# Semaphore and wait placement in a raw-Bass pipelined embedding, retention-attention and MoE block kernel: token-id loading, row gather, LayerNorm and top-2 waits, and use of the shared PSUM bank by the output transpose

A Trainium2 kernel in raw Bass, reviewed for correctness before it was run.

## The reference

~~~python
import numpy as np
import jax
import jax.numpy as jnp
def _softmax(x, axis=-1):
    return jax.nn.softmax(x, axis=axis)
def _gelu(x):
    return jax.nn.gelu(x, approximate=True)
def _silu(x):
    return jax.nn.silu(x)
def _sigmoid(x):
    return jax.nn.sigmoid(x)
def _layernorm(x, axis=-1, eps=1e-05):
    m = jnp.mean(x, axis=axis, keepdims=True)
    v = jnp.var(x, axis=axis, keepdims=True)
    return (x - m) / jnp.sqrt(v + eps)
def _scatter_add(tgt, idx, src, axis=0):
    return tgt.at[idx].add(src)
def _segment_sum(src, seg, n):
    return jax.ops.segment_sum(src, seg, n)
kernel_name = 'mk_lm_tower_d1_tok_ids512_r4_8cd2f6'
def setup_inputs(seed: int=0):
    np.random.seed(seed)
    _w = jnp.asarray
    def _rec_inputs():
        import jax
        import jax.numpy as jnp
        _rk = jax.random.key(seed)
        x = jax.random.randint(jax.random.fold_in(_rk, 1), (32, 256), 0, 1250, jnp.int32)
        return x
    x = _rec_inputs()
    def _L0_tok_setup():
        import jax, jax.numpy as jnp
        import numpy as np
        import math
        D_MODEL = 128
        MAX_LEN = 1250
        def _make_pe(max_len=MAX_LEN, d_model=D_MODEL):
            position = np.arange(max_len, dtype=np.float32)[:, None]
            div_term = np.exp(np.arange(0, d_model, 2, dtype=np.float32) * -(math.log(10000.0) / d_model))
            pe = np.zeros((max_len, d_model), dtype=np.float32)
            pe[:, 0::2] = np.sin(position * div_term)
            pe[:, 1::2] = np.cos(position * div_term)
            return jnp.asarray(pe)
        key = jax.random.key(seed)
        k1, _ = jax.random.split(key)
        delta_t = jax.random.randint(k1, (64, 1024), 0, MAX_LEN, dtype=jnp.int64 if jax.config.read('jax_enable_x64') else jnp.int32)
        pe = _make_pe()
        return {'delta_t': delta_t, 'pe': pe}
    _L0_tok_all = _L0_tok_setup()
    _L0_tok_in = {k: v for k, v in _L0_tok_all.items() if k in ('pe',)}
    del _L0_tok_all
    def _L0_attn_setup():
        import jax, jax.numpy as jnp
        import numpy as np
        B, S, D_IN = (8, 512, 128)
        H = 128
        GAMMA = 0.984375
        CHUNK = 2
        COUNTER = 1
        def _decay_matrix(s, gamma):
            i = jnp.arange(s)
            diff = i[:, None] - i[None, :]
            mask = diff >= 0
            Dm = jnp.where(mask, jnp.float32(gamma) ** jnp.where(mask, diff, 0).astype(jnp.float32), 0.0)
            Dm = Dm / jnp.sqrt(Dm.sum(-1))
            return Dm
        key = jax.random.key(seed)
        k1, k2 = jax.random.split(key, 2)
        x = jax.random.normal(k1, (B, S, D_IN), dtype=jnp.float32)
        W = jax.random.normal(k2, (D_IN, 3 * H), dtype=jnp.float32) * 0.02
        b = jnp.zeros((3 * H,), dtype=jnp.float32)
        return {'x': x, 'W': W, 'b': b}
    _L0_attn_all = _L0_attn_setup()
    _L0_attn_in = {k: v for k, v in _L0_attn_all.items() if k in ('W', 'b')}
    del _L0_attn_all
    def _L0_ffn_setup():
        import jax, jax.numpy as jnp
        import numpy as np
        K = 2
        key = jax.random.key(seed)
        ks = jax.random.split(key, 6)
        B, T, d, E, dff = (2, 512, 128, 8, 512)
        x = jax.random.normal(ks[0], (B, T, d), dtype=jnp.float32)
        Wg = jax.random.normal(ks[1], (d, E), dtype=jnp.float32) * 0.02
        W1 = jax.random.normal(ks[2], (E, d, dff), dtype=jnp.float32) * 0.02
        b1 = jnp.zeros((E, dff), dtype=jnp.float32)
        W2 = jax.random.normal(ks[3], (E, dff, d), dtype=jnp.float32) * 0.02
        b2 = jnp.zeros((E, d), dtype=jnp.float32)
        return {'x': x, 'Wg': Wg, 'W1': W1, 'b1': b1, 'W2': W2, 'b2': b2}
    _L0_ffn_all = _L0_ffn_setup()
    _L0_ffn_in = {k: v for k, v in _L0_ffn_all.items() if k in ('Wg', 'W1', 'b1', 'W2', 'b2')}
    del _L0_ffn_all
    return {'x': x, 'L0_tok_pe': _L0_tok_in['pe'], 'L0_attn_W': _L0_attn_in['W'], 'L0_attn_b': _L0_attn_in['b'], 'L0_ffn_Wg': _L0_ffn_in['Wg'], 'L0_ffn_W1': _L0_ffn_in['W1'], 'L0_ffn_b1': _L0_ffn_in['b1'], 'L0_ffn_W2': _L0_ffn_in['W2'], 'L0_ffn_b2': _L0_ffn_in['b2']}
def reference(x, L0_tok_pe, L0_attn_W, L0_attn_b, L0_ffn_Wg, L0_ffn_W1, L0_ffn_b1, L0_ffn_W2, L0_ffn_b2):
    import jax
    import jax.numpy as jnp
    def _L0_tok_ref(delta_t, pe):
        import jax, jax.numpy as jnp
        import numpy as np
        import math
        D_MODEL = 128
        MAX_LEN = 1250
        def _make_pe(max_len=MAX_LEN, d_model=D_MODEL):
            position = np.arange(max_len, dtype=np.float32)[:, None]
            div_term = np.exp(np.arange(0, d_model, 2, dtype=np.float32) * -(math.log(10000.0) / d_model))
            pe = np.zeros((max_len, d_model), dtype=np.float32)
            pe[:, 0::2] = np.sin(position * div_term)
            pe[:, 1::2] = np.cos(position * div_term)
            return jnp.asarray(pe)
        return pe[delta_t]
    def _L0_attn_ref(x, W, b):
        import jax, jax.numpy as jnp
        import numpy as np
        B, S, D_IN = (8, 512, 128)
        H = 128
        GAMMA = 0.984375
        CHUNK = 2
        COUNTER = 1
        def _decay_matrix(s, gamma):
            i = jnp.arange(s)
            diff = i[:, None] - i[None, :]
            mask = diff >= 0
            Dm = jnp.where(mask, jnp.float32(gamma) ** jnp.where(mask, diff, 0).astype(jnp.float32), 0.0)
            Dm = Dm / jnp.sqrt(Dm.sum(-1))
            return Dm
        Bv, s, d = x.shape
        h = W.shape[1] // 3
        Dm = _decay_matrix(s, GAMMA)
        Dsub = jax.lax.dynamic_slice(Dm, (COUNTER, COUNTER), (CHUNK, CHUNK))
        nc = s // CHUNK
        gc = jnp.float32(GAMMA) ** CHUNK
        gv = jnp.float32(GAMMA) ** (CHUNK - 1 - COUNTER)
        gq = jnp.float32(GAMMA) ** (COUNTER + 1)
        inv_sqrt_h = 1.0 / jnp.sqrt(jnp.float32(h))
        qkv = x @ W + b
        qkv = qkv.reshape(Bv, nc, CHUNK, 3 * h).transpose(1, 0, 2, 3)
        def step(state, qkv_t):
            q, k, v = jnp.split(qkv_t, 3, axis=-1)
            s_new = state * gc + jnp.einsum('bch,bcm->bhm', k, v * gv)
            att = jnp.einsum('bch,bdh->bcd', q, k) * inv_sqrt_h * Dsub
            denom = jnp.maximum(jnp.abs(att.sum(axis=1)), 1.0)
            att = att / denom[:, None, :]
            out = jnp.einsum('bcd,bdh->bch', att, v) + jnp.einsum('bch,bhm->bcm', q, state) * gq
            return (s_new, out)
        state0 = jnp.zeros((Bv, h, h), dtype=x.dtype)
        _, outs = jax.lax.scan(step, state0, qkv)
        return outs.transpose(1, 0, 2, 3).reshape(Bv, s, h)
    def _L0_ffn_ref(x, Wg, W1, b1, W2, b2):
        import jax, jax.numpy as jnp
        import numpy as np
        K = 2
        logits = jnp.einsum('btd,de->bte', x, Wg)
        probs = jax.nn.softmax(logits, axis=-1)
        top_p, _top_i = jax.lax.top_k(probs, K)
        top_p = top_p / jnp.sum(top_p, axis=-1, keepdims=True)
        b2_sum = jnp.sum(b2, axis=0)
        out = jnp.zeros_like(x)
        for i in range(K):
            w_in = x * top_p[..., i:i + 1]
            h = jax.nn.gelu(jnp.einsum('btd,edf->ebtf', w_in, W1) + b1[:, None, None, :], approximate=False)
            out = out + jnp.einsum('ebtf,efd->btd', h, W2) + b2_sum
        return out
    h = _L0_tok_ref(x, L0_tok_pe)
    h = h + _L0_attn_ref(_layernorm(h, axis=-1), L0_attn_W, L0_attn_b)
    h = h + _L0_ffn_ref(_layernorm(h, axis=-1), L0_ffn_Wg, L0_ffn_W1, L0_ffn_b1, L0_ffn_W2, L0_ffn_b2)
    return h
_drawn_inputs = setup_inputs
def setup_inputs(seed=0):
    import zlib
    import numpy as np
    out = dict(_drawn_inputs(seed))
    spreads = {'L0_attn_b': (0.0, 0.1), 'L0_ffn_b1': (0.0, 0.1), 'L0_ffn_b2': (0.0, 0.1)}
    factors = {}
    for name, (base, spread) in spreads.items():
        noise = np.random.default_rng([zlib.crc32(name.encode()), seed]).standard_normal(out[name].shape)
        drawn = base * np.exp(spread * noise) if base else spread * noise
        out[name] = jnp.asarray(drawn.astype(out[name].dtype))
    for name, factor in factors.items():
        out[name] = (out[name] * factor).astype(out[name].dtype)
    return out
~~~

## The kernel before

This version failed with a semaphore race:

~~~text
SemaphoreRace: SP (I-63) increments semaphore 114:ids_in from 16 to 32 and is not ordered after Pool (I-157)'s wait for it >= 16, which can be met by SP (I-52) (incremented it to 16) and also by this update: on hardware the wait may pass after either.
~~~

~~~python
from contextlib import ExitStack
import numpy as np
import concourse.bass as bass
from concourse import mybir
F32 = mybir.dt.float32
F32R = mybir.dt.float32r
I32 = mybir.dt.int32
ALU = mybir.AluOpType
ACT = mybir.ActivationFunctionType
AX_X = mybir.AxisListType.X
P = 128
D = 128
SEQ = 256
BLK = 512
TILES = BLK // P
SEQS = BLK // SEQ
EXPERTS = 8
CHUNKS = 32
TOPK = 2
GAMMA = 0.984375
EPS = 1e-5
LAG = 4
ZBUFS = 4
SCORE_W = 3 * P
POOL_AT = {"rstd1": 1, "rstd2": 18, "exp": 24, "gather": (10, 11, 12, 13)}
DVE_AT = {"stats1": 0, "moments1": 1, "norm1": 3, "xa_lo": 5, "out": 9, "v": 10, "att0": 12, "att1": 13,
          "att2": 14, "h_mid": 16, "stats2": 17, "moments2": 18, "norm2": 20, "x_lo": 22, "top": 24, "gate": 26}
ACT_AT = {"yT": 3, "xa_hi": 4, "q": 7, "k": 8, "x_hi": 21}
PE_AT = {"xaT": 5, "q": 7, "k": 8, "yT": 9, "v": 10, "scores0": 11, "scores1": 12, "attended": 16, "xT": 22,
         "logits": 24}
ROW_B1, ROW_BQKV, ROW_B2 = 0, CHUNKS, CHUNKS + 3
ROWS = ROW_B2 + EXPERTS
def attention_factors():
    chunk = np.arange(P) // 2
    gap = chunk[None, :] - chunk[:, None]
    diag = np.where(gap > 0, GAMMA ** (2.0 * np.maximum(gap, 0)), 0.0)
    off = GAMMA ** (2.0 * (gap + P // 2))
    between = np.concatenate([diag, off, diag], axis=1)
    norm = [np.sqrt(sum(GAMMA ** k for k in range(i + 1))) for i in range(3)]
    within = np.zeros((P, P))
    for s in range(P):
        for c in range(2):
            t = 2 * (s // 2) + c
            if t >= s:
                within[s, t] = GAMMA ** (t - s) / norm[1 + s % 2] / np.sqrt(float(D))
    return between.astype(np.float32), within.astype(np.float32)
def build(nc, tok, pe, w_qkv, b_qkv, w_gate, w1, b1, w2, b2, between_d, within_d, ident_d, out, gate_d):
    blocks = tok.shape[0] * tok.shape[1] // BLK
    tok_v = tok.rearrange("b (t p) -> p (b t)", p=P)
    out_v = out.rearrange("b (t p) d -> p (b t) d", p=P)
    ctx = ExitStack()
    with ctx:
        ctx.enter_context(nc.allow_non_contiguous_dma(reason="token ids and gate weights: 4-byte elements"))
        def sb(name, shape, dt=F32):
            return ctx.enter_context(nc.sbuf_tensor(name, shape, dt))
        def sem(name):
            return ctx.enter_context(nc.semaphore(name))
        w1_raw = sb("w1_raw", [P, CHUNKS, P])
        w1_hi = sb("w1_hi", [P, CHUNKS, P], F32R)
        w1_lo = sb("w1_lo", [P, CHUNKS, P], F32R)
        w2_sb = sb("w2_sb", [P, CHUNKS, D])
        wa_raw = sb("wa_raw", [P, 3 * D + EXPERTS])
        wa_hi = sb("wa_hi", [P, 3 * D + EXPERTS], F32R)
        wa_lo = sb("wa_lo", [P, 3 * D + EXPERTS], F32R)
        between = sb("between", [P, SCORE_W])
        within = sb("within", [P, P])
        ident = sb("ident", [P, P])
        rows = sb("rows", [ROWS, P])
        cols = sb("cols", [P, ROWS])
        b2_sum = sb("b2_sum", [P, 1])
        b2_twice = sb("b2_twice", [P, 1])
        bv = sb("bv", [P, D])
        minus_half = sb("minus_half", [P, TILES])
        eps = sb("eps", [P, TILES])
        euler = sb("euler", [P, TILES, TOPK])
        ids = sb("ids", [P, blocks * TILES], I32)
        ids_now = sb("ids_now", [P, TILES], I32)
        h_tok = sb("h_tok", [P, 2, TILES, D])
        stats = sb("stats", [P, TILES, 6])
        mean_var = sb("mean_var", [P, TILES, 2])
        var_eps = sb("var_eps", [P, TILES])
        rstd = sb("rstd", [P, TILES])
        xn = sb("xn", [P, TILES, D])
        xa_hi = sb("xa_hi", [P, BLK], F32R)
        xa_lo = sb("xa_lo", [P, BLK], F32R)
        qT = sb("qT", [P, BLK])
        kT = sb("kT", [P, BLK])
        v_sb = sb("v_sb", [P, TILES, D])
        att_in = sb("att_in", [P, TILES, P])
        att = sb("att", [P, SEQS, SCORE_W])
        att_sum = sb("att_sum", [P, TILES])
        att_abs = sb("att_abs", [P, TILES])
        att_den = sb("att_den", [P, TILES])
        att_rden = sb("att_rden", [P, TILES])
        h_mid = sb("h_mid", [P, 2, TILES, D])
        x_hi = sb("x_hi", [P, 2, BLK], F32R)
        x_lo = sb("x_lo", [P, 2, BLK], F32R)
        top = sb("top", [P, TILES, 8])
        top_rel = sb("top_rel", [P, TILES, TOPK])
        top_exp = sb("top_exp", [P, TILES, TOPK])
        top_sum = sb("top_sum", [P, TILES])
        top_rsum = sb("top_rsum", [P, TILES])
        gate = sb("gate", [P, TOPK, TILES])
        gate_all = sb("gate_all", [P, 2, TOPK, BLK])
        zs = sb("zs", [P, ZBUFS, TOPK, BLK])
        g = sb("g", [P, ZBUFS, TOPK, BLK])
        s = sb("s", [P, ZBUFS, BLK])
        yT = sb("yT", [P, BLK])
        o = sb("o", [P, TILES, D])
        z = [ctx.enter_context(nc.psum_tensor(f"z{i}", [P, BLK], F32)) for i in range(ZBUFS)]
        acc = [ctx.enter_context(nc.psum_tensor(f"acc{i}", [P, BLK], F32)) for i in range(2)]
        even = ctx.enter_context(nc.psum_tensor("even", [P, BLK], F32))
        odd = ctx.enter_context(nc.psum_tensor("odd", [P, BLK], F32))
        wa_in, w1_in, w2_in, const_in, rows_in = (sem(n) for n in ("wa_in", "w1_in", "w2_in", "const_in", "rows_in"))
        wa_hi_ok, wa_lo_ok, w1_hi_ok, w1_lo_ok = (sem(n) for n in ("wa_hi_ok", "wa_lo_ok", "w1_hi_ok", "w1_lo_ok"))
        cols_psum, cols_ok, b2_ok, b2_twice_ok, pool_consts = (
            sem(n) for n in ("cols_psum", "cols_ok", "b2_ok", "b2_twice_ok", "pool_consts"))
        ids_in, ids_now_ok, rows_gathered = sem("ids_in"), sem("ids_now_ok"), sem("rows_gathered")
        ln = [{n: sem(f"ln{w}_{n}") for n in ("stats", "moments", "var_eps", "rstd", "normed")} for w in (1, 2)]
        xaT_psum, xa_hi_ok, xa_lo_ok = sem("xaT_psum"), sem("xa_hi_ok"), sem("xa_lo_ok")
        q_psum, q_ok, k_psum, k_ok, v_psum, v_ok = (
            sem(n) for n in ("q_psum", "q_ok", "k_psum", "k_ok", "v_psum", "v_ok"))
        scores, att_in_ok, att_abs_ok, att_den_ok, att_rden_ok, att_between, att_ok = (
            sem(n) for n in ("scores", "att_in_ok", "att_abs_ok", "att_den_ok", "att_rden_ok", "att_between", "att_ok"))
        attended, h_mid_ok = sem("attended"), sem("h_mid_ok")
        xT_psum, x_hi_ok, x_lo_ok = sem("xT_psum"), sem("x_hi_ok"), sem("x_lo_ok")
        logits, top_ok, top_rel_ok, top_exp_ok, top_sum_ok, top_rsum_ok, gate_ok = (
            sem(n) for n in ("logits", "top_ok", "top_rel_ok", "top_exp_ok", "top_sum_ok", "top_rsum_ok", "gate_ok"))
        gate_out, gate_in = sem("gate_out"), sem("gate_in")
        z_ok, zs_ok, g_ok, s_ok = sem("z_ok"), sem("zs_ok"), sem("g_ok"), sem("s_ok")
        mixed, yT_ok, y_psum, o_ok, stored = (sem(n) for n in ("mixed", "yT_ok", "y_psum", "o_ok", "stored"))
        def run_blocks(body_of):
            eng, body = body_of
            body(0, 0)
            with eng.Fori(0, (blocks - 4) // 2) as j:
                body(j * 2 + 1, 1)
                body(j * 2 + 2, 0)
            body(blocks - 3, 1)
            body(blocks - 2, 0, rows_left=False)
            body(blocks - 1, 1, rows_left=False, front_left=False)
        def first(b, n=1):
            return isinstance(b, int) and b < n
        block = ctx.enter_context(nc.Block())
        @block.sync
        def _(sp):
            def spread_gate(a, par):
                sp.wait_ge(gate_ok, a + 1)
                sp.dma_start(gate_d[par].rearrange("k (t p) -> p k t", p=P), gate[:]).then_inc(gate_out, 16)
                sp.wait_ge(gate_out, a * 16 + 16)
                if not first(a, 2):
                    sp.wait_ge(zs_ok, a * CHUNKS - CHUNKS)
                sp.dma_start(gate_all[:, par], gate_d[par:par + 1].broadcast_to([P, TOPK, BLK])).then_inc(gate_in, 16)
            def store(b):
                sp.wait_ge(o_ok, b + 1)
                sp.dma_start(out_v[:, bass.ds(b * TILES, TILES), :], o[:]).then_inc(stored, 16)
            sp.dma_start(ids[:, 0:TILES], tok_v[:, 0:TILES]).then_inc(ids_in, 16)
            sp.dma_start(ident[:], ident_d).then_inc(const_in, 16)
            sp.dma_start(wa_raw[:, 0:3 * D], w_qkv).then_inc(wa_in, 16)
            sp.dma_start(wa_raw[:, 3 * D:], w_gate).then_inc(wa_in, 16)
            sp.dma_start(rows[ROW_BQKV:ROW_B2, :], b_qkv.rearrange("(r d) -> r d", d=P)).then_inc(rows_in, 16)
            sp.dma_start(rows[ROW_B1:ROW_BQKV, :], b1.rearrange("e (c f) -> (e c) f", f=P)).then_inc(rows_in, 16)
            sp.dma_start(rows[ROW_B2:ROWS, :], b2).then_inc(rows_in, 16)
            sp.dma_start(bv[:], b_qkv[2 * D:3 * D].rearrange("(o d) -> o d", o=1).broadcast_to([P, D])
                         ).then_inc(const_in, 16)
            sp.dma_start(between[:], between_d).then_inc(const_in, 16)
            sp.dma_start(within[:], within_d).then_inc(const_in, 16)
            sp.dma_start(w1_raw[:].rearrange("p (e c) f -> p e (c f)", e=EXPERTS),
                         w1.rearrange("e d f -> d e f")).then_inc(w1_in, 16)
            sp.dma_start(ids[:, TILES:], tok_v[:, TILES:]).then_inc(ids_in, 16)
            sp.dma_start(w2_sb[:], w2.rearrange("e (c f) d -> f (e c) d", f=P)).then_inc(w2_in, 16)
            spread_gate(0, 0)
            def body(b, par, rows_left=True, front_left=True):
                if not first(b):
                    store(b - 1)
                if front_left:
                    spread_gate(b + 1, 1 - par)
            run_blocks((sp, body))
            store(blocks - 1)
            sp.wait_ge(stored, 16 * blocks)
        @block.gpsimd
        def _(pool):
            def gather(a, par, t):
                if t == 0:
                    if not first(a, 2):
                        pool.wait_ge(h_mid_ok, a - 1)
                        pool.wait_ge(rows_gathered, a * (16 * TILES))
                    pool.tensor_copy(ids_now[:], ids[:, bass.ds(a * TILES, TILES)]).then_inc(ids_now_ok, 1)
                    pool.wait_ge(pool_consts, 3)
                    pool.wait_ge(ids_now_ok, a + 1)
                pool.indirect_dma_start(out=h_tok[:, par, t, :], out_offset=None, in_=pe,
                                        in_offset=bass.IndirectOffsetOnAxis(ap=ids_now[:, t:t + 1], axis=0)
                                        ).then_inc(rows_gathered, 16)
            def rstd_of(w, a):
                pool.wait_ge(ln[w]["moments"], a * TILES + TILES)
                pool.tensor_tensor(var_eps[:], mean_var[:, :, 1], eps[:], ALU.add).then_inc(ln[w]["var_eps"], 1)
                pool.wait_ge(ln[w]["var_eps"], a + 1)
                pool.tensor_tensor(rstd[:], var_eps[:], minus_half[:], ALU.pow).then_inc(ln[w]["rstd"], 1)
            def exps(a):
                pool.wait_ge(top_rel_ok, a + 1)
                pool.tensor_tensor(top_exp[:], euler[:], top_rel[:], ALU.pow).then_inc(top_exp_ok, 1)
            def add(b, c):
                pool.wait_ge(g_ok, b * CHUNKS + (c + 1))
                if not (first(b) and c < ZBUFS):
                    pool.wait_ge(mixed, b * CHUNKS + (c - ZBUFS + 1))
                pool.tensor_tensor(s[:, c % ZBUFS, :], g[:, c % ZBUFS, 0, :], g[:, c % ZBUFS, 1, :],
                                   ALU.add).then_inc(s_ok, 1)
            pool.memset(minus_half[:], -0.5).then_inc(pool_consts, 1)
            pool.memset(eps[:], EPS).then_inc(pool_consts, 1)
            pool.memset(euler[:], float(np.e)).then_inc(pool_consts, 1)
            pool.wait_ge(ids_in, 16)
            for t in range(TILES):
                gather(0, 0, t)
            rstd_of(0, 0)
            pool.wait_ge(ids_in, 32)
            pool.wait_ge(rows_gathered, 16 * TILES)
            for t in range(TILES):
                gather(1, 1, t)
            rstd_of(1, 0)
            exps(0)
            def body(b, par, rows_left=True, front_left=True):
                for c in range(CHUNKS):
                    add(b, c)
                    if front_left and c == POOL_AT["rstd1"]:
                        rstd_of(0, b + 1)
                    if rows_left and c in POOL_AT["gather"]:
                        gather(b + 2, par, POOL_AT["gather"].index(c))
                    if front_left and c == POOL_AT["rstd2"]:
                        rstd_of(1, b + 1)
                    if front_left and c == POOL_AT["exp"]:
                        exps(b + 1)
            run_blocks((pool, body))
        @block.scalar
        def _(act):
            b1_col, b_col = cols[:, ROW_B1:ROW_BQKV], cols[:, ROW_BQKV:ROW_B2]
            def round_off(dst, src, done):
                act.activation(dst, src, ACT.Copy).then_inc(done, 1)
            def xa_high(a):
                act.wait_ge(xaT_psum, a + 1)
                round_off(xa_hi[:], even[:], xa_hi_ok)
            def project(a, psum, psum_ok, dst, ok, bias):
                act.wait_ge(psum_ok, a + 1)
                act.activation(dst[:], psum[:], ACT.Identity, bias=bias).then_inc(ok, 1)
            def x_high(a, par):
                act.wait_ge(xT_psum, a + 1)
                round_off(x_hi[:, par, :], even[:], x_hi_ok)
            def y_bias(b, par):
                act.wait_ge(mixed, b * CHUNKS + CHUNKS)
                if not first(b):
                    act.wait_ge(y_psum, b)
                act.activation(yT[:], acc[par][:], ACT.Identity, bias=b2_twice[:, 0:1]).then_inc(yT_ok, 1)
            def gelus(b, c):
                act.wait_ge(zs_ok, b * CHUNKS + (c + 1))
                if not (first(b) and c < ZBUFS):
                    act.wait_ge(s_ok, b * CHUNKS + (c - ZBUFS + 1))
                act.activation(g[:, c % ZBUFS], zs[:, c % ZBUFS], ACT.Gelu,
                               bias=b1_col[:, c:c + 1]).then_inc(g_ok, 1)
            act.wait_ge(wa_in, 32)
            round_off(wa_hi[:], wa_raw[:], wa_hi_ok)
            act.wait_ge(cols_psum, 1)
            act.activation(cols[:], odd[:, 0:ROWS], ACT.Copy).then_inc(cols_ok, 1)
            act.wait_ge(cols_ok, 1)
            xa_high(0)
            act.wait_ge(w1_in, 16)
            for e in range(EXPERTS):
                part = slice(e * CHUNKS // EXPERTS, (e + 1) * CHUNKS // EXPERTS)
                round_off(w1_hi[:, part], w1_raw[:, part], w1_hi_ok)
                if e == 0:
                    project(0, odd, q_psum, qT, q_ok, b_col[:, 0:1])
                    project(0, even, k_psum, kT, k_ok, b_col[:, 1:2])
            x_high(0, 0)
            act.wait_ge(b2_twice_ok, 1)
            def body(b, par, rows_left=True, front_left=True):
                for c in range(CHUNKS):
                    gelus(b, c)
                    if c == ACT_AT["yT"] and not first(b):
                        y_bias(b - 1, 1 - par)
                    if not front_left:
                        continue
                    if c == ACT_AT["xa_hi"]:
                        xa_high(b + 1)
                    if c == ACT_AT["q"]:
                        project(b + 1, odd, q_psum, qT, q_ok, b_col[:, 0:1])
                    if c == ACT_AT["k"]:
                        project(b + 1, even, k_psum, kT, k_ok, b_col[:, 1:2])
                    if c == ACT_AT["x_hi"]:
                        x_high(b + 1, 1 - par)
            run_blocks((act, body))
            y_bias(blocks - 1, 1)
        @block.vector
        def _(dve):
            def statistics(w, a, src, ready, count):
                dve.wait_ge(ready, count)
                for t in range(TILES):
                    dve.bn_stats(stats[:, t, :], src[:, t, :]).then_inc(ln[w]["stats"], 1)
            def moments(w, a):
                dve.wait_ge(const_in, 64)
                dve.wait_ge(ln[w]["stats"], a * TILES + TILES)
                for t in range(TILES):
                    dve.bn_aggr(mean_var[:, t, :], stats[:, t, :]).then_inc(ln[w]["moments"], 1)
            def normalise(w, a, src):
                dve.wait_ge(ln[w]["rstd"], a + 1)
                for t in range(TILES):
                    dve.tensor_scalar(xn[:, t, :], src[:, t, :], mean_var[:, t, 0:1], rstd[:, t:t + 1],
                                      ALU.subtract, ALU.mult).then_inc(ln[w]["normed"], 1)
            def low(dst, psum, hi, hi_ok, count, done):
                dve.wait_ge(hi_ok, count)
                dve.tensor_tensor(dst, psum, hi.bitcast(F32), ALU.subtract).then_inc(done, 1)
            def v_bias(a):
                dve.wait_ge(v_psum, a + 1)
                dve.tensor_tensor(v_sb[:], even[:].rearrange("p (t d) -> p t d", t=TILES),
                                  bv[:].rearrange("p (o d) -> p o d", o=1).broadcast_to([P, TILES, D]), ALU.add
                                  ).then_inc(v_ok, 1)
            def diagonal(n):
                at = (n % 2) * 2 * P
                return slice(at, at + P)
            def att_seq(a, r):
                bank = (odd, even)[r]
                dve.wait_ge(scores, a * SEQS + (r + 1))
                for n in (2 * r, 2 * r + 1):
                    dve.tensor_tensor_reduce(att_in[:, n, :], bank[:, diagonal(n)], within[:], 1.0, 0.0,
                                             ALU.mult, ALU.add, att_sum[:, n:n + 1]).then_inc(att_in_ok, 1)
                dve.tensor_tensor(att[:, r, :], bank[:, 0:SCORE_W], between[:], ALU.mult).then_inc(att_between, 1)
            def att_norm(a):
                dve.wait_ge(att_in_ok, a * TILES + TILES)
                dve.scalar_tensor_tensor(out=att_abs[:], in0=att_sum[:], scalar=-1.0, in1=att_sum[:],
                                         op0=ALU.mult, op1=ALU.max).then_inc(att_abs_ok, 1)
                dve.wait_ge(att_abs_ok, a + 1)
                dve.tensor_scalar(att_den[:], att_abs[:], 1.0, None, ALU.max).then_inc(att_den_ok, 1)
                dve.wait_ge(att_den_ok, a + 1)
                dve.reciprocal(att_rden[:], att_den[:]).then_inc(att_rden_ok, 1)
                dve.wait_ge(att_rden_ok, a + 1)
                for n in range(TILES):
                    here = att[:, n // 2, diagonal(n)]
                    dve.wait_ge(att_between, a * SEQS + (n // 2 + 1))
                    dve.scalar_tensor_tensor(out=here, in0=att_in[:, n, :], scalar=att_rden[:, n:n + 1], in1=here,
                                             op0=ALU.mult, op1=ALU.add).then_inc(att_ok, 1)
            def residual(a, par):
                dve.wait_ge(attended, a + 1)
                dve.tensor_tensor(h_mid[:, par], odd[:].rearrange("p (t d) -> p t d", t=TILES), h_tok[:, par],
                                  ALU.add).then_inc(h_mid_ok, 1)
            def top_two(a):
                dve.wait_ge(const_in, 64)
                dve.wait_ge(logits, a + 1)
                for t in range(TILES):
                    dve.max(top[:, t, :], odd[:, t * EXPERTS:(t + 1) * EXPERTS]).then_inc(top_ok, 1)
                dve.wait_ge(top_ok, a * TILES + TILES)
                dve.tensor_tensor(top_rel[:], top[:, :, 0:TOPK], top[:, :, 0:1].broadcast_to([P, TILES, TOPK]),
                                  ALU.subtract).then_inc(top_rel_ok, 1)
            def gates(a):
                dve.wait_ge(top_exp_ok, a + 1)
                dve.tensor_tensor(top_sum[:], top_exp[:, :, 0], top_exp[:, :, 1], ALU.add).then_inc(top_sum_ok, 1)
                dve.wait_ge(top_sum_ok, a + 1)
                dve.reciprocal(top_rsum[:], top_sum[:]).then_inc(top_rsum_ok, 1)
                dve.wait_ge(top_rsum_ok, a + 1)
                if not first(a):
                    dve.wait_ge(gate_out, a * 16)
                dve.tensor_tensor(gate[:], top_exp[:].rearrange("p t k -> p k t"),
                                  top_rsum[:].rearrange("p (o t) -> p o t", o=1).broadcast_to([P, TOPK, TILES]),
                                  ALU.mult).then_inc(gate_ok, 1)
            def finish(b, par):
                dve.wait_ge(y_psum, b + 1)
                if not first(b):
                    dve.wait_ge(stored, b * 16)
                dve.tensor_tensor(o[:], odd[:].rearrange("p (t d) -> p t d", t=TILES), h_mid[:, par],
                                  ALU.add).then_inc(o_ok, 1)
            def scale(b, par, c):
                if c == 0:
                    dve.wait_ge(gate_in, b * 16 + 16)
                dve.wait_ge(z_ok, b * CHUNKS + (c + 1))
                if not (first(b) and c < ZBUFS):
                    dve.wait_ge(g_ok, b * CHUNKS + (c - ZBUFS + 1))
                both = z[c % ZBUFS][:].rearrange("p (o n) -> p o n", o=1).broadcast_to([P, TOPK, BLK])
                dve.tensor_tensor(zs[:, c % ZBUFS], both, gate_all[:, par], ALU.mult).then_inc(zs_ok, 1)
            statistics(0, 0, h_tok[:, 0], rows_gathered, 16 * TILES)
            moments(0, 0)
            normalise(0, 0, h_tok[:, 0])
            low(wa_lo[:], wa_raw[:], wa_hi[:], wa_hi_ok, 1, wa_lo_ok)
            dve.wait_ge(cols_ok, 1)
            dve.reduce_sum(b2_sum[:], cols[:, ROW_B2:ROWS], AX_X).then_inc(b2_ok, 1)
            dve.wait_ge(b2_ok, 1)
            dve.tensor_scalar(b2_twice[:], b2_sum[:], float(TOPK), None, ALU.mult).then_inc(b2_twice_ok, 1)
            low(xa_lo[:], even[:], xa_hi[:], xa_hi_ok, 1, xa_lo_ok)
            dve.wait_ge(const_in, 64)
            def w1_low(e):
                part = slice(e * CHUNKS // EXPERTS, (e + 1) * CHUNKS // EXPERTS)
                low(w1_lo[:, part], w1_raw[:, part], w1_hi[:, part], w1_hi_ok, e + 1, w1_lo_ok)
            v_bias(0)
            att_seq(0, 0)
            att_seq(0, 1)
            att_norm(0)
            for e in range(EXPERTS // 2):
                w1_low(e)
            residual(0, 0)
            statistics(1, 0, h_mid[:, 0], h_mid_ok, 1)
            moments(1, 0)
            normalise(1, 0, h_mid[:, 0])
            for e in range(EXPERTS // 2, EXPERTS):
                w1_low(e)
            low(x_lo[:, 0], even[:], x_hi[:, 0], x_hi_ok, 1, x_lo_ok)
            top_two(0)
            gates(0)
            def body(b, par, rows_left=True, front_left=True):
                a, nxt = b + 1, 1 - par
                for c in range(CHUNKS):
                    scale(b, par, c)
                    if c == DVE_AT["out"] and not first(b):
                        finish(b - 1, nxt)
                    if not front_left:
                        continue
                    if c == DVE_AT["stats1"]:
                        statistics(0, a, h_tok[:, nxt], rows_gathered, a * (16 * TILES) + 16 * TILES)
                    if c == DVE_AT["moments1"]:
                        moments(0, a)
                    if c == DVE_AT["norm1"]:
                        normalise(0, a, h_tok[:, nxt])
                    if c == DVE_AT["xa_lo"]:
                        low(xa_lo[:], even[:], xa_hi[:], xa_hi_ok, a + 1, xa_lo_ok)
                    if c == DVE_AT["v"]:
                        v_bias(a)
                    if c == DVE_AT["att0"]:
                        att_seq(a, 0)
                    if c == DVE_AT["att1"]:
                        att_seq(a, 1)
                    if c == DVE_AT["att2"]:
                        att_norm(a)
                    if c == DVE_AT["h_mid"]:
                        residual(a, nxt)
                    if c == DVE_AT["stats2"]:
                        statistics(1, a, h_mid[:, nxt], h_mid_ok, a + 1)
                    if c == DVE_AT["moments2"]:
                        moments(1, a)
                    if c == DVE_AT["norm2"]:
                        normalise(1, a, h_mid[:, nxt])
                    if c == DVE_AT["x_lo"]:
                        low(x_lo[:, nxt], even[:], x_hi[:, nxt], x_hi_ok, a + 1, x_lo_ok)
                    if c == DVE_AT["top"]:
                        top_two(a)
                    if c == DVE_AT["gate"]:
                        gates(a)
            run_blocks((dve, body))
            finish(blocks - 1, 1)
        @block.tensor
        def _(te):
            def passes(psum, w_hi, w_lo, m_hi, m_lo):
                te.matmul(psum, w_hi, m_hi, start=True, stop=False)
                te.matmul(psum, w_hi, m_lo, start=False, stop=False)
                return te.matmul(psum, w_lo, m_hi, start=False, stop=True)
            def turn(a, normed, bank, bank_free, free_count, done):
                if free_count is not None:
                    te.wait_ge(bank_free, free_count)
                te.wait_ge(normed, a * TILES + TILES)
                for t in range(TILES):
                    tr = te.transpose(bank[:, t * P:(t + 1) * P], xn[:, t, :], ident[:])
                tr.then_inc(done, 1)
            def xa_turn(a):
                turn(a, ln[0]["normed"], even, x_lo_ok, None if first(a) else a, xaT_psum)
            def query(a):
                te.wait_ge(xa_lo_ok, a + 1)
                if not first(a):
                    te.wait_ge(top_rel_ok, a)
                passes(odd[:], wa_hi[:, 0:D], wa_lo[:, 0:D], xa_hi[:], xa_lo[:]).then_inc(q_psum, 1)
            def key(a):
                passes(even[:], wa_hi[:, D:2 * D], wa_lo[:, D:2 * D], xa_hi[:], xa_lo[:]).then_inc(k_psum, 1)
            def y_turn(b):
                te.wait_ge(yT_ok, b + 1)
                for t in range(TILES):
                    tr = te.transpose(odd[:, t * P:(t + 1) * P], yT[:, t * P:(t + 1) * P], ident[:])
                tr.then_inc(y_psum, 1)
            def value(a):
                te.wait_ge(k_ok, a + 1)
                for t in range(TILES):
                    tok_t = slice(t * P, (t + 1) * P)
                    mm = passes(even[:, tok_t], xa_hi[:, tok_t], xa_lo[:, tok_t], wa_hi[:, 2 * D:3 * D],
                                wa_lo[:, 2 * D:3 * D])
                mm.then_inc(v_psum, 1)
            def score(a, r):
                if r == 0:
                    te.wait_ge(q_ok, a + 1)
                    te.wait_ge(k_ok, a + 1)
                    if not first(a):
                        te.wait_ge(o_ok, a - 1)
                else:
                    te.wait_ge(v_ok, a + 1)
                bank, at = (odd, even)[r], r * SEQ
                te.matmul(bank[:, 0:2 * P], kT[:, at:at + P], qT[:, at:at + 2 * P], start=True, stop=True)
                te.matmul(bank[:, 2 * P:3 * P], kT[:, at + P:at + 2 * P], qT[:, at + P:at + 2 * P],
                          start=True, stop=True).then_inc(scores, 1)
            def attend(a):
                te.wait_ge(v_ok, a + 1)
                te.wait_ge(att_ok, a * TILES + TILES)
                for r in range(SEQS):
                    at, t0 = r * SEQ, 2 * r
                    te.matmul(odd[:, at:at + P], att[:, r, 0:P], v_sb[:, t0, :], start=True, stop=True)
                    te.matmul(odd[:, at + P:at + 2 * P], att[:, r, P:2 * P], v_sb[:, t0, :], start=True, stop=False)
                    mm = te.matmul(odd[:, at + P:at + 2 * P], att[:, r, 2 * P:3 * P], v_sb[:, t0 + 1, :],
                                   start=False, stop=True)
                mm.then_inc(attended, 1)
            def x_turn(a):
                turn(a, ln[1]["normed"], even, None, None, xT_psum)
            def logit(a, par):
                te.wait_ge(x_lo_ok, a + 1)
                for t in range(TILES):
                    tok_t = slice(t * P, (t + 1) * P)
                    mm = passes(odd[:, t * EXPERTS:(t + 1) * EXPERTS], x_hi[:, par, tok_t], x_lo[:, par, tok_t],
                                wa_hi[:, 3 * D:], wa_lo[:, 3 * D:])
                mm.then_inc(logits, 1)
            def hidden(b, par, c):
                if not (first(b) and c < ZBUFS):
                    te.wait_ge(zs_ok, b * CHUNKS + (c - ZBUFS + 1))
                passes(z[c % ZBUFS][:], w1_hi[:, c, :], w1_lo[:, c, :], x_hi[:, par], x_lo[:, par]).then_inc(z_ok, 1)
            def mix(b, par, c):
                te.wait_ge(s_ok, b * CHUNKS + (c + 1))
                if c == 0 and not first(b, 2):
                    te.wait_ge(yT_ok, b - 1)
                te.matmul(acc[par][:], w2_sb[:, c, :], s[:, c % ZBUFS, :], start=c == 0, stop=c == CHUNKS - 1
                          ).then_inc(mixed, 1)
            te.wait_ge(const_in, 64)
            te.wait_ge(rows_in, 48)
            te.transpose(odd[:, 0:ROWS], rows[:], ident[0:ROWS, 0:ROWS]).then_inc(cols_psum, 1)
            xa_turn(0)
            te.wait_ge(wa_lo_ok, 1)
            te.wait_ge(cols_ok, 1)
            query(0)
            key(0)
            value(0)
            score(0, 0)
            score(0, 1)
            attend(0)
            x_turn(0)
            logit(0, 0)
            te.wait_ge(w1_lo_ok, EXPERTS)
            te.wait_ge(w2_in, 16)
            def body(b, par, rows_left=True, front_left=True):
                a, nxt = b + 1, 1 - par
                for c in range(CHUNKS):
                    hidden(b, par, c)
                    if c >= LAG:
                        mix(b, par, c - LAG)
                    elif not first(b):
                        mix(b - 1, nxt, CHUNKS + c - LAG)
                    if c == PE_AT["yT"] and not first(b):
                        y_turn(b - 1)
                    if not front_left:
                        continue
                    if c == PE_AT["xaT"]:
                        xa_turn(a)
                    if c == PE_AT["q"]:
                        query(a)
                    if c == PE_AT["k"]:
                        key(a)
                    if c == PE_AT["v"]:
                        value(a)
                    if c == PE_AT["scores0"]:
                        score(a, 0)
                    if c == PE_AT["scores1"]:
                        score(a, 1)
                    if c == PE_AT["attended"]:
                        attend(a)
                    if c == PE_AT["xT"]:
                        x_turn(a)
                    if c == PE_AT["logits"]:
                        logit(a, nxt)
            run_blocks((te, body))
            for c in range(CHUNKS - LAG, CHUNKS):
                mix(blocks - 1, 1, c)
            y_turn(blocks - 1)
_INS = ["x", "L0_tok_pe", "L0_attn_W", "L0_attn_b", "L0_ffn_Wg", "L0_ffn_W1", "L0_ffn_b1", "L0_ffn_W2", "L0_ffn_b2"]
def kernel(**inputs):
    import concourse.bacc as bacc
    from concourse.bass_utils import run_bass_kernel_spmd
    nc = bacc.Bacc("TRN2", target_bir_lowering=False, num_devices=1)
    arrays = {f"in_{n}": np.ascontiguousarray(inputs[n]) for n in _INS}
    between, within = attention_factors()
    arrays.update(const_between=between, const_within=within, const_ident=np.eye(P, dtype=np.float32))
    args = [nc.dram_tensor(n, a.shape, mybir.dt.from_np(a.dtype), kind="ExternalInput").ap() for n, a in arrays.items()]
    shape = (*inputs["x"].shape, D)
    out = nc.dram_tensor("out_h", shape, F32, kind="ExternalOutput").ap()
    gate_d = nc.dram_tensor("gate_by_token", (2, TOPK, BLK), F32, kind="Internal").ap()
    build(nc, *args, out, gate_d)
    r = run_bass_kernel_spmd(nc, [arrays], core_ids=[0])
    return r.results[0]["out_h"]
~~~

## The change

The token ids arrive in two DMAs, and each now gets its own semaphore, so that the first gather can start before the remaining ids land. Copying ids on Pool is split from waiting for them. Those waits, and the LayerNorm-statistics and logits waits on Vector, are taken just before the expert-stream instruction of the same step. The output transpose now waits for the last reader of bank `odd` before it writes there, and redundant waits on constants are dropped.

~~~diff
--- before.py
+++ after.py
@@ -21,9 +21,9 @@
 EPS = 1e-5
 LAG = 4
 ZBUFS = 4
 SCORE_W = 3 * P
-POOL_AT = {"rstd1": 1, "rstd2": 18, "exp": 24, "gather": (10, 11, 12, 13)}
+POOL_AT = {"rstd1": 1, "rstd2": 18, "exp": 24, "ids": 9, "gather": (10, 11, 12, 13)}
 DVE_AT = {"stats1": 0, "moments1": 1, "norm1": 3, "xa_lo": 5, "out": 9, "v": 10, "att0": 12, "att1": 13,
           "att2": 14, "h_mid": 16, "stats2": 17, "moments2": 18, "norm2": 20, "x_lo": 22, "top": 24, "gate": 26}
 ACT_AT = {"yT": 3, "xa_hi": 4, "q": 7, "k": 8, "x_hi": 21}
 PE_AT = {"xaT": 5, "q": 7, "k": 8, "yT": 9, "v": 10, "scores0": 11, "scores1": 12, "attended": 16, "xT": 22,
@@ -114,9 +114,9 @@
         wa_in, w1_in, w2_in, const_in, rows_in = (sem(n) for n in ("wa_in", "w1_in", "w2_in", "const_in", "rows_in"))
         wa_hi_ok, wa_lo_ok, w1_hi_ok, w1_lo_ok = (sem(n) for n in ("wa_hi_ok", "wa_lo_ok", "w1_hi_ok", "w1_lo_ok"))
         cols_psum, cols_ok, b2_ok, b2_twice_ok, pool_consts = (
             sem(n) for n in ("cols_psum", "cols_ok", "b2_ok", "b2_twice_ok", "pool_consts"))
-        ids_in, ids_now_ok, rows_gathered = sem("ids_in"), sem("ids_now_ok"), sem("rows_gathered")
+        first_ids_in, ids_in, ids_now_ok, rows_gathered = sem("first_ids_in"), sem("ids_in"), sem("ids_now_ok"), sem("rows_gathered")
         ln = [{n: sem(f"ln{w}_{n}") for n in ("stats", "moments", "var_eps", "rstd", "normed")} for w in (1, 2)]
         xaT_psum, xa_hi_ok, xa_lo_ok = sem("xaT_psum"), sem("xa_hi_ok"), sem("xa_lo_ok")
         q_psum, q_ok, k_psum, k_ok, v_psum, v_ok = (
             sem(n) for n in ("q_psum", "q_ok", "k_psum", "k_ok", "v_psum", "v_ok"))
@@ -152,9 +152,9 @@
                 sp.dma_start(gate_all[:, par], gate_d[par:par + 1].broadcast_to([P, TOPK, BLK])).then_inc(gate_in, 16)
             def store(b):
                 sp.wait_ge(o_ok, b + 1)
                 sp.dma_start(out_v[:, bass.ds(b * TILES, TILES), :], o[:]).then_inc(stored, 16)
-            sp.dma_start(ids[:, 0:TILES], tok_v[:, 0:TILES]).then_inc(ids_in, 16)
+            sp.dma_start(ids[:, 0:TILES], tok_v[:, 0:TILES]).then_inc(first_ids_in, 16)
             sp.dma_start(ident[:], ident_d).then_inc(const_in, 16)
             sp.dma_start(wa_raw[:, 0:3 * D], w_qkv).then_inc(wa_in, 16)
             sp.dma_start(wa_raw[:, 3 * D:], w_gate).then_inc(wa_in, 16)
             sp.dma_start(rows[ROW_BQKV:ROW_B2, :], b_qkv.rearrange("(r d) -> r d", d=P)).then_inc(rows_in, 16)
@@ -178,16 +178,17 @@
             store(blocks - 1)
             sp.wait_ge(stored, 16 * blocks)
         @block.gpsimd
         def _(pool):
+            def take_ids(a):
+                if not first(a, 2):
+                    pool.wait_ge(rows_gathered, a * (16 * TILES))
+                pool.tensor_copy(ids_now[:], ids[:, bass.ds(a * TILES, TILES)]).then_inc(ids_now_ok, 1)
+            def await_ids(a):
+                pool.wait_ge(ids_now_ok, a + 1)
+                if not first(a, 2):
+                    pool.wait_ge(h_mid_ok, a - 1)
             def gather(a, par, t):
-                if t == 0:
-                    if not first(a, 2):
-                        pool.wait_ge(h_mid_ok, a - 1)
-                        pool.wait_ge(rows_gathered, a * (16 * TILES))
-                    pool.tensor_copy(ids_now[:], ids[:, bass.ds(a * TILES, TILES)]).then_inc(ids_now_ok, 1)
-                    pool.wait_ge(pool_consts, 3)
-                    pool.wait_ge(ids_now_ok, a + 1)
                 pool.indirect_dma_start(out=h_tok[:, par, t, :], out_offset=None, in_=pe,
                                         in_offset=bass.IndirectOffsetOnAxis(ap=ids_now[:, t:t + 1], axis=0)
                                         ).then_inc(rows_gathered, 16)
             def rstd_of(w, a):
@@ -206,21 +207,29 @@
                                    ALU.add).then_inc(s_ok, 1)
             pool.memset(minus_half[:], -0.5).then_inc(pool_consts, 1)
             pool.memset(eps[:], EPS).then_inc(pool_consts, 1)
             pool.memset(euler[:], float(np.e)).then_inc(pool_consts, 1)
-            pool.wait_ge(ids_in, 16)
+            pool.wait_ge(first_ids_in, 16)
+            take_ids(0)
+            await_ids(0)
             for t in range(TILES):
                 gather(0, 0, t)
             rstd_of(0, 0)
-            pool.wait_ge(ids_in, 32)
+            pool.wait_ge(ids_in, 16)
             pool.wait_ge(rows_gathered, 16 * TILES)
+            take_ids(1)
+            await_ids(1)
             for t in range(TILES):
                 gather(1, 1, t)
             rstd_of(1, 0)
             exps(0)
             def body(b, par, rows_left=True, front_left=True):
                 for c in range(CHUNKS):
+                    if rows_left and c == POOL_AT["gather"][0]:
+                        await_ids(b + 2)
                     add(b, c)
+                    if rows_left and c == POOL_AT["ids"]:
+                        take_ids(b + 2)
                     if front_left and c == POOL_AT["rstd1"]:
                         rstd_of(0, b + 1)
                     if rows_left and c in POOL_AT["gather"]:
                         gather(b + 2, par, POOL_AT["gather"].index(c))
@@ -291,11 +300,11 @@
             def statistics(w, a, src, ready, count):
                 dve.wait_ge(ready, count)
                 for t in range(TILES):
                     dve.bn_stats(stats[:, t, :], src[:, t, :]).then_inc(ln[w]["stats"], 1)
+            def await_statistics(w, a):
+                dve.wait_ge(ln[w]["stats"], a * TILES + TILES)
             def moments(w, a):
-                dve.wait_ge(const_in, 64)
-                dve.wait_ge(ln[w]["stats"], a * TILES + TILES)
                 for t in range(TILES):
                     dve.bn_aggr(mean_var[:, t, :], stats[:, t, :]).then_inc(ln[w]["moments"], 1)
             def normalise(w, a, src):
                 dve.wait_ge(ln[w]["rstd"], a + 1)
@@ -337,11 +346,11 @@
             def residual(a, par):
                 dve.wait_ge(attended, a + 1)
                 dve.tensor_tensor(h_mid[:, par], odd[:].rearrange("p (t d) -> p t d", t=TILES), h_tok[:, par],
                                   ALU.add).then_inc(h_mid_ok, 1)
+            def await_logits(a):
+                dve.wait_ge(logits, a + 1)
             def top_two(a):
-                dve.wait_ge(const_in, 64)
-                dve.wait_ge(logits, a + 1)
                 for t in range(TILES):
                     dve.max(top[:, t, :], odd[:, t * EXPERTS:(t + 1) * EXPERTS]).then_inc(top_ok, 1)
                 dve.wait_ge(top_ok, a * TILES + TILES)
                 dve.tensor_tensor(top_rel[:], top[:, :, 0:TOPK], top[:, :, 0:1].broadcast_to([P, TILES, TOPK]),
@@ -371,8 +380,9 @@
                     dve.wait_ge(g_ok, b * CHUNKS + (c - ZBUFS + 1))
                 both = z[c % ZBUFS][:].rearrange("p (o n) -> p o n", o=1).broadcast_to([P, TOPK, BLK])
                 dve.tensor_tensor(zs[:, c % ZBUFS], both, gate_all[:, par], ALU.mult).then_inc(zs_ok, 1)
             statistics(0, 0, h_tok[:, 0], rows_gathered, 16 * TILES)
+            await_statistics(0, 0)
             moments(0, 0)
             normalise(0, 0, h_tok[:, 0])
             low(wa_lo[:], wa_raw[:], wa_hi[:], wa_hi_ok, 1, wa_lo_ok)
             dve.wait_ge(cols_ok, 1)
@@ -391,18 +401,26 @@
             for e in range(EXPERTS // 2):
                 w1_low(e)
             residual(0, 0)
             statistics(1, 0, h_mid[:, 0], h_mid_ok, 1)
+            await_statistics(1, 0)
             moments(1, 0)
             normalise(1, 0, h_mid[:, 0])
             for e in range(EXPERTS // 2, EXPERTS):
                 w1_low(e)
             low(x_lo[:, 0], even[:], x_hi[:, 0], x_hi_ok, 1, x_lo_ok)
+            await_logits(0)
             top_two(0)
             gates(0)
             def body(b, par, rows_left=True, front_left=True):
                 a, nxt = b + 1, 1 - par
                 for c in range(CHUNKS):
+                    if front_left and c == DVE_AT["moments1"]:
+                        await_statistics(0, a)
+                    if front_left and c == DVE_AT["moments2"]:
+                        await_statistics(1, a)
+                    if front_left and c == DVE_AT["top"]:
+                        await_logits(a)
                     scale(b, par, c)
                     if c == DVE_AT["out"] and not first(b):
                         finish(b - 1, nxt)
                     if not front_left:
@@ -460,9 +478,10 @@
                     te.wait_ge(top_rel_ok, a)
                 passes(odd[:], wa_hi[:, 0:D], wa_lo[:, 0:D], xa_hi[:], xa_lo[:]).then_inc(q_psum, 1)
             def key(a):
                 passes(even[:], wa_hi[:, D:2 * D], wa_lo[:, D:2 * D], xa_hi[:], xa_lo[:]).then_inc(k_psum, 1)
-            def y_turn(b):
+            def y_turn(b, bank_read, count):
+                te.wait_ge(bank_read, count)
                 te.wait_ge(yT_ok, b + 1)
                 for t in range(TILES):
                     tr = te.transpose(odd[:, t * P:(t + 1) * P], yT[:, t * P:(t + 1) * P], ident[:])
                 tr.then_inc(y_psum, 1)
@@ -538,9 +557,12 @@
                         mix(b, par, c - LAG)
                     elif not first(b):
                         mix(b - 1, nxt, CHUNKS + c - LAG)
                     if c == PE_AT["yT"] and not first(b):
-                        y_turn(b - 1)
+                        if front_left:
+                            y_turn(b - 1, q_ok, a + 1)
+                        else:
+                            y_turn(b - 1, top_rel_ok, b + 1)
                     if not front_left:
                         continue
                     if c == PE_AT["xaT"]:
                         xa_turn(a)
@@ -562,9 +584,9 @@
                         logit(a, nxt)
             run_blocks((te, body))
             for c in range(CHUNKS - LAG, CHUNKS):
                 mix(blocks - 1, 1, c)
-            y_turn(blocks - 1)
+            y_turn(blocks - 1, o_ok, blocks - 1)
 _INS = ["x", "L0_tok_pe", "L0_attn_W", "L0_attn_b", "L0_ffn_Wg", "L0_ffn_W1", "L0_ffn_b1", "L0_ffn_W2", "L0_ffn_b2"]
 def kernel(**inputs):
     import concourse.bacc as bacc
     from concourse.bass_utils import run_bass_kernel_spmd
~~~

## The check

The check is the build for the chip, then a run in the instruction-level simulator with its race detector on. The run must end, and the outputs must be finite and agree with the reference within bounds. The ways it can end:

A. it passes
B. a data race: two accesses to the same memory (SBUF, PSUM or DRAM) that nothing orders, a PSUM bank conflict among them
C. a semaphore race: a wait that different increments can meet, or an increment or clear that is not ordered with a wait and can change what the wait sees
D. deadlock or hang: instructions wait on each other for ever, whether the build finds the cycle, the simulator stops, or the run times out
E. NaN or inf turns up in an output or on the way
F. wrong values: finite, but they differ from the reference by more than the check allows
G. a read of memory that was never written or still holds another tile's data, or an access out of bounds
H. the build refuses the kernel: no space, an operand or instruction that the hardware rules do not allow, or a check of the builder such as low-precision accumulation
I. the chip stops the program with an error

## The review, before the run

**Ids and gather.** `first_ids_in` and `ids_in` each receive exactly one DMA and one wait for 16, so neither wait can be met by another DMA. `take_ids(0)` reads columns 0–3, and `take_ids(1)` and later read the rest after `ids_in`.

`ids_now` is rewritten only after `pool.wait_ge(rows_gathered, a * (16 * TILES))`, so all earlier gathers have finished with it. `await_ids` requires `h_mid_ok >= a - 1`, so `residual(a-2)` has read the `h_tok` half being overwritten.

`rows_gathered` rises by 64 per block. Vector waits for `(b+1)*64+64` in body b, c=0. Pool's next increments come after `add(b,10)`, which follows `g_ok` and `zs_ok` from Vector's c=10. They are therefore ordered after that wait. In the prologue, `rstd_of(0, 0)` gives the same order.

**Other DMA semaphores.**
- `const_in` gets 4×16 and is waited for at 64; `wa_in` 32; `rows_in` 48; `w1_in` and `w2_in` 16.
- `gate_out`, `gate_in` and `stored`: each next DMA is gated by `gate_ok` or `o_ok`, which Vector raises after its own wait.

**Compute semaphores.** Each has one incrementing engine. Waits with slack (`s_ok`, `w1_hi_ok`, `yT_ok >= b-1`, some of them `>= 0`) let the producer run ahead. Increments from one in-order engine keep their meaning, unlike two DMAs. A detector that treated them alike would refuse this.

**Removed waits.** `pool_consts` is no longer waited on. The three memsets precede `tensor_copy(ids_now)` on Pool, whose completion is awaited through `ids_now_ok` before any `rstd_of` or `exps`. This relies on in-order completion on Pool. The GPSIMD page of the Trainium skill says an instruction completes only when all eight cores are done and that each core works through the queue in turn, so the order holds. PE's single increment on the last transpose relies on the same property. This place deserves the least trust. On Vector, `const_in` is still awaited before `v_bias(0)`, the first use of `bv`, `within` or `between`.

**Bank `odd`, body b, a=b+1.**
- `query(a)` writes at c=7 after `top_rel_ok >= a`.
- ACT reads it, raising `q_ok` to a+1.
- `y_turn(b-1, q_ok, a + 1)` writes at c=9.
- `finish(b-1)` reads it, raising `o_ok` to b.
- `score(a,0)` waits for `o_ok >= a-1 = b`.
- `attend` waits for `att_ok`; `logit` follows `residual` through `x_lo_ok`.

In body 15, `top_rel_ok >= 16` is `top_two(15)`. The last `y_turn` needs `o_ok >= 15`, which is `finish(14)`.

**Bank `even`.** xaT, k, v, scores and xT are separated by `x_lo_ok`, `xa_lo_ok`, `k_ok`, `v_ok` and `normed`. ACT and Vector reads are serialised by `xa_hi_ok` and `x_hi_ok`. `z` and `acc` are guarded by `zs_ok` and `yT_ok`.

**Deadlock from the hoisted waits.**
- `await_logits(a)` before `scale(b,24)`: PE's c=24 needs `zs_ok` 21, `s_ok` 21 and `x_lo_ok` from Vector's c=22, all earlier.
- `await_statistics` waits on Vector's own previous step.
- `await_ids` before `add(b,10)` needs `residual(b)`, done in body b-1 (or the prologue).
- `y_turn` at c=9 needs ACT c=7, which needs `zs_ok` 8, `s_ok` 4 and `q_psum` from PE c=7.

No cycle found.

**Loops.** There are 16 blocks: body 0, six trips covering 1–12, then 13, 14 and 15. Parities alternate correctly, and body 13 gathers block 15, the last.

**SBUF reuse.** `gate_all` waits for `zs_ok >= (a-1)*32`. `top_rsum` is protected by the `gate_in` wait at c=0. `h_mid`, `xn`, `rstd`, `mean_var` and `o` each have a chain from reader to next writer.

**Values.** `within` divides by the key column's norm, as the broadcast in the reference does. `between` has γ^(2·gap). `b2_twice` matches K=2. The change does not touch the arithmetic.

**Build.** One more semaphore takes the total to 67; with `ids_in` numbered 114 the last lies near 166, below 256.

A 65, B 8, C 11, D 4, E 1, F 4, G 2, H 4, I 1

Forecast: A

## The result

The version passed the check.

## Why

**Token ids.** This is the place that the earlier run decides. There, two SP transfers incremented `ids_in`, and Pool waited for 16 while the second transfer could already be running. The tool named that wait as one that either increment could meet.

Now `first_ids_in` gets 16 from the first transfer and `ids_in` gets 16 from the second. Pool waits for 16 on each, so no wait has a second source. The DMA page of the Trainium skill gives the hardware reason: a transfer's increments arrive piecemeal from several engines, so two transfers in flight on one semaphore can fill a count together.

Leaving the second wait at 32 would have hung Pool, since `ids_in` now ends at 16 (not run).

**`ids_now` and the gathers.** `take_ids(b + 2)` first waits for `rows_gathered` to reach (b+2)·64, which is every gather of blocks 0 to b+1. `await_ids(b + 2)` asks `h_mid_ok` for b+1, raised by `residual(b)` one body earlier, or in the prologue for b = 0. A count of b+2 would need `residual(b+1)`, which runs at step 16 of the same body. Pool would stop before `add(b, 10)`. PE reaches `attend` only after `mix(b, 12)`, which needs that later `s_ok`, so nothing would move (not run).

**Bank `odd` at PE step 9.** `query(a)` writes the bank at step 7, and ACT reads it in its own step 7. Up to this write, PE's other waits reach no further than `zs_ok` b·32+6, `s_ok` b·32+6, `yT_ok` b and, in `query(a)`, `xa_lo_ok` a+1 with the steps before it. ACT meets its share of these by step 5, before it reads `odd`. `y_turn(b - 1, q_ok, a + 1)` closes that gap, because the count a+1 is reached only by the read of block a. A count of a is already met by the previous block and would leave PE's write unordered against ACT's read.

In body 15 there is no next block. `q_ok` ends at 16, so the same wait for a+1 = 17 would never be met. That branch uses `top_rel_ok` at 16 instead, and the last call uses `o_ok` at 15, raised by `finish(14)`.

**Waits moved ahead of the expert stream.** `await_logits(a)` now stands before `scale(b, 24)`. PE's step 24 needs `zs_ok` b·32+21, raised by step 20 on Vector, and `x_lo_ok`, raised by step 22. Both come earlier on Vector. Placed before step 22's `low`, the wait would block Vector ahead of the increment that PE's `logit` needs: a deadlock (not run).

**Dropped constant waits.** The three memsets precede `tensor_copy(ids_now[:], ...)` on Pool, and `await_ids(0)` waits for that copy before any use of the constants. Vector still has `dve.wait_ge(const_in, 64)` before `v_bias(0)`.

**What is not settled.** The earlier run reports one fault and shows nothing beyond it. Whether the old `y_turn` would also have been refused, and whether the semaphore split alone would have passed, is not run. The pass covers all the changes together.

## On a chip

No run on a chip is shown, so the accuracy there of the fp32r hi/lo matmuls and of the `Gelu` table remains open. The PSUM page of the Trainium skill says that two engines touching one bank and quadrant at once raise an error on hardware. By the code, `q_ok`, `top_rel_ok`, `o_ok`, `att_ok` and, for `logit` after `residual`, the chain through `x_lo_ok` keep PE and the readers of `odd` apart in the bodies.

## The review in hindsight

The forecast was right. The deciding step was the first: "each receive exactly one DMA and one wait for 16, so neither wait can be met by another DMA". This closes the only fault the earlier run had shown.

The chain for bank `odd`, the counts for the moved waits and the argument for the dropped ones then covered places where this change could have added a race or a hang. They include the special cases of body 15 and of the last `y_turn` after it.

The review kept 11 for C because many waits let a compute engine run ahead of the count. The pass shows that the detector accepts those increments as used here. The review's distinction, that increments from one in-order engine "keep their meaning, unlike two DMAs", held.

One thing was left uncounted. The review showed that `q_ok` orders `y_turn` after ACT's read, but not that the remaining PE waits at step 9 leave that read open. So it did not show that this new wait is necessary; the forecast did not depend on it.

## What to carry to other kernels

When two DMAs that may be in flight together increment one semaphore, a wait for the first one's share can be met by the other. Give each its own semaphore and lower the later wait's count to match, or keep one semaphore and wait only for the full total. When a PSUM bank serves several stages, list its writers and readers in step order and find the wait, with its count, that stands between each read and the next write. When a wait is moved earlier, check that everything its producer needs from the waiting engine still comes before it, and recount it for bodies in which a stage is left out.
